# A change to a kernel

A Trainium2 kernel in raw Bass. Each change is traced through the code before it is run; then its result is given, and at the end why.

## The inputs

From the reference program:

~~~python
kernel_name = 'mk_seq_preln_d1_jaxref_r4_d279df'
_drawn_inputs = setup_inputs
def setup_inputs(seed: int=0):
    np.random.seed(seed)
    _w = jnp.asarray
    def _L0_attn_setup():
        import jax, jax.numpy as jnp
        import numpy as np
        N_HEADS = 16
        def _rope_tables(C, d_head):
            i = jnp.arange(d_head // 2, dtype=jnp.float32)
            theta = jnp.power(10000.0, -2.0 * (i - 1.0) / d_head)
            ang = jnp.arange(C, dtype=jnp.float32)[:, None] * theta[None, :]
            return (jnp.cos(ang), jnp.sin(ang))
        def _rotate(t, cos, sin):
            te, to = (t[..., 0::2], t[..., 1::2])
            re = te * cos - to * sin
            ro = te * sin + to * cos
            return jnp.stack([re, ro], axis=-1).reshape(t.shape)
        key = jax.random.key(seed)
        k1, k2, k3 = jax.random.split(key, 3)
        B, C, D = (2, 512, 256)
        x = jax.random.normal(k1, (B, C, D), dtype=jnp.float32)
        Wqkv = jax.random.normal(k2, (D, 3 * D), dtype=jnp.float32) * 0.02
        Wout = jax.random.normal(k3, (D, D), dtype=jnp.float32) * 0.02
        bout = jnp.zeros((D,), dtype=jnp.float32)
        return {'x': x, 'Wqkv': Wqkv, 'Wout': Wout, 'bout': bout}
    _L0_attn_in = _L0_attn_setup()
    def _L0_ffn_setup():
        import jax, jax.numpy as jnp
        import numpy as np
        D_MODEL = 256
        EXPERT_DIM = 128
        N_EXPERTS = 8
        TOP_K = 2
        def _sq_relu(h):
            return jnp.square(jax.nn.relu(h))
        key = jax.random.key(seed)
        ks = jax.random.split(key, 6)
        s = 0.02
        x = jax.random.normal(ks[0], (2, 512, D_MODEL), dtype=jnp.float32)
        Ws1 = jax.random.normal(ks[1], (D_MODEL, EXPERT_DIM), dtype=jnp.float32) * s
        Ws2 = jax.random.normal(ks[2], (EXPERT_DIM, D_MODEL), dtype=jnp.float32) * s
        W1 = jax.random.normal(ks[3], (N_EXPERTS, D_MODEL, EXPERT_DIM), dtype=jnp.float32) * s
        W2 = jax.random.normal(ks[4], (N_EXPERTS, EXPERT_DIM, D_MODEL), dtype=jnp.float32) * s
        Wr = jax.random.normal(ks[5], (D_MODEL, N_EXPERTS), dtype=jnp.float32) * s
        return {'x': x, 'Ws1': Ws1, 'Ws2': Ws2, 'W1': W1, 'W2': W2, 'Wr': Wr}
    _L0_ffn_in = _L0_ffn_setup()
    _d = {'L0_attn_x': _L0_attn_in['x'], 'L0_attn_Wqkv': _L0_attn_in['Wqkv'], 'L0_attn_Wout': _L0_attn_in['Wout'], 'L0_attn_bout': _L0_attn_in['bout'], 'L0_ffn_Ws1': _L0_ffn_in['Ws1'], 'L0_ffn_Ws2': _L0_ffn_in['Ws2'], 'L0_ffn_W1': _L0_ffn_in['W1'], 'L0_ffn_W2': _L0_ffn_in['W2'], 'L0_ffn_Wr': _L0_ffn_in['Wr']}
    _x0 = _d['L0_attn_x']
    _d['L0_attn_x'] = jax.random.normal(jax.random.fold_in(jax.random.key(seed), 1), (8, 1024, 256), dtype=_x0.dtype)
    del _x0
    return _d
def setup_inputs(seed=0):
    import zlib
    import numpy as np
    out = dict(_drawn_inputs(seed))
    spreads = {'L0_attn_bout': (0.0, 0.1)}
    factors = {}
    for name, (base, spread) in spreads.items():
        noise = np.random.default_rng([zlib.crc32(name.encode()), seed]).standard_normal(out[name].shape)
        drawn = base * np.exp(spread * noise) if base else spread * noise
        out[name] = jnp.asarray(drawn.astype(out[name].dtype))
    for name, factor in factors.items():
        out[name] = (out[name] * factor).astype(out[name].dtype)
    return out
~~~

## The kernel

This version passes the check below. Parts that the changes do not touch are left out, as marked.

~~~python
import concourse.bass as bass
from concourse import mybir
from contextlib import ExitStack
import numpy as np
F32 = mybir.dt.float32
BF16 = mybir.dt.bfloat16
I32 = mybir.dt.int32
ALU = mybir.AluOpType
ACT = mybir.ActivationFunctionType
AXIS_X = mybir.AxisListType.X
B, C, D = 8, 1024, 256
H, DH = 16, 16
HG = 4
G = H // HG
P = 128
NB = C // P
KC = D // P
E, F = 8, 128
HALF = C // 2
PARTS, TERMS = 3, 6
ROWS = TERMS * DH
EPS = 1e-5
SCALE = 1.0 / DH ** 0.5
RING = 3
Q_TERMS = (0, 0, 0, 1, 1, 2)
K_TERMS = (0, 1, 2, 0, 1, 0)
FILLS = 2 * 2 * TERMS
CHUNKS = [
    [(0, 0, 0, 512, 512), (1, 0, 1, 512, 512)],
    [(0, 0, 2, 512, 512), (1, 0, 3, 512, 512)],
    [(0, 0, 4, 512, 512), (1, 0, 7, 896, 128), (1, 128, 5, 640, 384)],
    [(0, 0, 0, 0, 512), (1, 0, 6, 768, 256), (1, 256, 2, 256, 256)],
    [(0, 0, 1, 128, 384), (0, 384, 3, 384, 128)],
]
DIAGONALS = {2: [(0, 2, 512), (640, 1, 0)], 3: [(0, 2, 512), (768, 1, 0)], 4: [(0, 2, 384)]}
MASKS = {c: len(d) * HG for c, d in DIAGONALS.items()}
MASKS_UNIT = sum(MASKS.values())
def unit_steps():
    steps, dens = [], [("den", j, i) for j in range(HG) for i in range(NB)]
    for c, count in zip(range(5), (7, 7, 6, 6, 6)):
        steps += [("num", c, j) for j in (range(HG) if c < 4 else range(0, HG, 2))]
        steps += [dens.pop(0) for _ in range(count)]
    return steps
STEPS = unit_steps()
NSTEP = len(STEPS)
LAST_STEP = {c: max(s for s, x in enumerate(STEPS) if x[:2] == ("num", c)) for c in range(5)}
FIRST_DEN = next(s for s, x in enumerate(STEPS) if x[0] == "den")
PIECES = [(0, 0), (0, 1), (1, 0), (1, 1), (2, 0), (2, 1), (2, 2), (3, 1), (3, 0), (3, 2), (4, 0), (4, 1)]
PV_STEPS = [
    (6, 11, 21, 22, 30, 32, 34, 39, 42, 43, 47, 49),
    (8, 10, 16, 22, 32, 33, 36, 39, 42, 43, 47, 49),
    (8, 10, 16, 20, 30, 32, 34, 39, 42, 43, 47, 49),
    (7, 10, 17, 20, 30, 32, 37, 39, 42, 43, 47, 49),
]
PV_AT = [dict(zip(steps, PIECES)) for steps in PV_STEPS]
CHUNK_END = [(0, 1), (1, 1), (2, 2), (3, 2), (4, 1)]
Y_FIRST, Y_LAST = [(0, 0), (3, 0)], [(3, 1), (4, 1)]
TAKE_Y = [42, 41, 40, 41]
LOW_LAG = 3
RECIPROCALS = 27
SIDE = [
    {0: ("v", 0), 4: ("v", 1), 9: ("qk", 0), 13: ("v", 2), 16: ("qk", 1), 19: ("qk", 2), 26: ("qk", 3),
     28: ("v", 3)},
    {0: ("qk", 0), 7: ("qk", 1), 11: ("qk", 2), 18: ("qk", 3), 24: ("norm", 0), 26: ("norm", 1),
     28: ("acc", 0), 29: ("acc", 1), 35: ("acc", 2), 38: ("acc", 3)},
    {0: ("qk", 0), 5: ("t2", 0), 7: ("qk", 1), 8: ("t2", 1), 11: ("qk", 2), 15: ("t2", 2), 17: ("qk", 3),
     19: ("t2", 3), 24: ("route", 0), 25: ("route", 1), 28: ("norm", 0), 31: ("norm", 1), 35: ("acc", 0),
     37: ("acc", 1), 39: ("route", 2), 41: ("acc", 2), 44: ("acc", 3)},
    {0: ("xt", 0), 3: ("xt", 1), 5: ("xt", 2), 8: ("xt", 3), 11: ("qk", 0), 16: ("ffn", 0), 18: ("qk", 1),
     21: ("ffn", 1), 23: ("qk", 2), 28: ("ffn", 2), 31: ("qk", 3), 34: ("ffn", 3), 36: ("ffn", 4),
     38: ("ffn", 5), 41: ("ffn", 6), 45: ("ffn", 7)},
]
IN_TWO = {("v", 0), ("v", 1), ("v", 2), ("v", 3), ("qk", 0), ("qk", 2)}
FFN = [("up", 0), ("up", 1), ("down", 0), ("up", 2), ("down", 1), ("up", 3), ("down", 2), ("down", 3)]
PAIR_OF = {1: 1, 2: 0}
LAST_TILES = [("route", 0), ("ffn", 0), ("ffn", 1), ("route", 1), ("ffn", 2), ("ffn", 3), ("route", 2),
              ("ffn", 4), ("ffn", 5), ("ffn", 6), ("ffn", 7)]
TILES = {"v": 4, "xt": 4, "qk": 4 * G, "norm": 4, "acc": 8, "t2": 4, "route": 3, "ffn": 8, "gen": 12 * E}
STATS2 = (1, 44)
STATS1 = {(1, 47): 0, (2, 7): 1, (2, 11): 2, (2, 14): 3, (2, 48): 4}
COPY = (1, 44)
GAP = (2, 36)
BRANCH = (3, 10)
def runs(kind, g, first, last):
    if first and (kind in ("t2", "route", "ffn") or kind in ("norm", "acc") and PAIR_OF[g] == 1):
        return False
    return not (last and (kind == "xt" or kind == "qk" and g == G - 1))
def block(nc, x, w_qkv, w_out, b_out, ws1, ws2, w1, w2, wr, cos_in, sin_in, out):
    x_v = x.rearrange("b (n p) d -> b p n d", p=P)
    out_v = out.rearrange("b (n p) d -> b p n d", p=P)
    scratch = nc.dram_tensor("qk_parts", (2, PARTS, 2, DH * HG, C), BF16, kind="Internal").ap()
    with ExitStack() as ctx:
        def sb(name, shape, dt=F32):
            return ctx.enter_context(nc.sbuf_tensor(name, shape, dt))
        def ps(name, shape):
            return ctx.enter_context(nc.psum_tensor(name, shape, F32))
        def sem(name):
            return ctx.enter_context(nc.semaphore(name))
        stack = sb("stack", [P, 2, 2, 2, HG * C], BF16)
        probs = sb("probs", [P, 2, HG, C])
        x_in = sb("x_in", [P, NB, D])
        xn = sb("xn", [P, 2, 2, D])
# ... lines 103 to 122 left out
        rot = sb("rot", [P, HALF])
        den = sb("den", [P, 2, NB, HG])
        rden = sb("rden", [P, NB, 2, HG])
        spread = [rest[:, :], rot[:, :]]
        stats = sb("stats", [P, NB, 6])
# ... lines 128 to 138 left out
        weight = sb("weight", [P, NB])
        prob = sb("prob", [P, NB, E])
        routed = sb("routed", [1, 1])
        routed_i = sb("routed_i", [1, 1], I32)
        gate = sb("gate", [P, 2 * P])
        w1_now = sb("w1_now", [P, KC, F])
        w2_now = sb("w2_now", [P, D])
        scores = ps("scores", [P, RING, 2 * HALF])
        y_ps = ps("y_ps", [P, HALF])
        side = ps("side", [P, HALF])[:, :]
        loaded = sem("loaded")
        tables_loaded = sem("tables_loaded")
        more_loaded = sem("more_loaded")
        consts = sem("consts")
        weights_ready = sem("weights_ready")
        x_loaded = sem("x_loaded")
        plain_sent = sem("plain_sent")
        rot_sent = sem("rot_sent")
        stacked = [sem("stacked0"), sem("stacked1")]
        out_sent = sem("out_sent")
        scores_ready = sem("scores_ready")
        exp_done = sem("exp_done")
        masked = sem("masked")
        chunk_used = sem("chunk_used")
        y_ready = sem("y_ready")
        y_taken = sem("y_taken")
        spread_ready = sem("spread_ready")
        den_used = sem("den_used")
        full = {k: sem(f"{k}_full") for k in TILES}
        taken = {k: sem(f"{k}_taken") for k in TILES}
        xn_ready = sem("xn_ready")
        xn2_ready = sem("xn2_ready")
        raw_ready = sem("raw_ready")
        middle_ready = sem("middle_ready")
        low_ready = sem("low_ready")
        x_acc_used = sem("x_acc_used")
        x_copied = sem("x_copied")
# ... lines 176 to 184 left out
        MORE_LOADS = 13
        held = {e: sem(f"held_{e}") for e in ("sp", "pool", "pe", "dve")}
        def at1(b, per, k):
            return b * per + k + 1
        def score_tile(n):
            return scores[:, n % RING, :]
        def bank(n):
            n %= 2 * RING
            return scores[:, n // 2, n % 2 * HALF:(n % 2 + 1) * HALF]
        def at(b, per, k):
            return b * per + k
        stage = probs[:, 0, 0, 0:KC * 2 * D].rearrange("p (k n) -> p k n", k=KC)
        @program.sync
        def _(sp):
            w_qkv_v = w_qkv.rearrange("(k p) n -> p k n", p=P)
            sp.dma_start(x_in[:, :, :], x_v[0]).then_inc(x_loaded, 16)
            sp.dma_start(stage, w_qkv_v[:, :, 0:2 * D]).then_inc(loaded, 16)
            sp.dma_start(cos_sb[:, :], cos_in).then_inc(tables_loaded, 16)
            sp.dma_start(sin_sb[:, :], sin_in).then_inc(tables_loaded, 16)
            sp.dma_start(w_v[:, :, :], w_qkv_v[:, :, 2 * D:3 * D]).then_inc(more_loaded, 16)
            wo_v = w_out.rearrange("(p a j d) n -> a j d p n", p=2, a=2, j=HG)
            for a in range(2):
                for j in range(HG):
                    sp.dma_start(w_o[32 * j + DH * a:32 * j + DH * (a + 1), :, :], wo_v[a, j]).then_inc(more_loaded, 16)
            sp.dma_start(bias[:, :], b_out.rearrange("(a n) -> a n", a=1).to_broadcast([P, D])).then_inc(more_loaded, 16)
            sp.dma_start(ws1_sb[:, :, :], ws1.rearrange("(k p) f -> p k f", p=P)).then_inc(more_loaded, 16)
            sp.dma_start(ws2_sb[:, :], ws2).then_inc(more_loaded, 16)
            sp.dma_start(wr_sb[:, :, 0:E], wr.rearrange("(k p) e -> p k e", p=P)).then_inc(more_loaded, 16)
            def send_parts(b, g, outs=None):
                parity = g % 2
                if not (isinstance(b, int) and b == 0 and g == 0):
                    sp.wait_ge(stacked[1 - parity], at(b, 2 * FILLS * 16, (g + parity) // 2 * FILLS * 16))
                    sp.sem_inc(held["sp"], 1)
                for half in range(2):
                    for kind, sent in ((0, plain_sent), (1, rot_sent)):
                        sp.wait_ge(low_ready, at(b, 16, 4 * g + 2 * half + kind + 1))
                        sp.sem_inc(held["sp"], 1)
                        sp.dma_start(scratch[kind, :, :, :, half * HALF:(half + 1) * HALF].rearrange("c s r t -> (s r) c t"),
                                     parts[:, kind, :, :]).then_inc(sent, 16)
                        if half == 1:
                            if kind == 0 and not (isinstance(b, int) and b == 0 and g < 2):
                                sp.wait_ge(scores_ready, at(b, G * NSTEP, (g - 1) * NSTEP))
                                sp.sem_inc(held["sp"], 1)
                            fill_stacks(b, g, kind, sent)
                    if outs is not None:
                        send_out(outs, half)
            def fill_stacks(b, g, kind, sent):
                parity = g % 2
                sp.wait_ge(sent, at(b, 8 * 16, 2 * 16 * (g + 1)))
                sp.sem_inc(held["sp"], 1)
                src = scratch[kind].rearrange("c s (d h) t -> c s d (h t)", h=HG)
                for a, terms in enumerate((Q_TERMS, K_TERMS)):
                    for term, part in enumerate(terms):
                        sp.dma_start(stack[term:ROWS:TERMS, parity, kind, a, :], src[part, a]).then_inc(stacked[parity], 16)
            def batch(b, first, last):
                for g in range(G):
                    if g < G - 1:
                        send_parts(b, g + 1)
                    elif not last:
                        send_parts(b + 1, 0, None if first else b - 1)
                    if g == 1 and not last:
                        sp.wait_ge(x_copied, at(b, 1, 1))
                        sp.sem_inc(held["sp"], 1)
                        sp.dma_start(x_in[:, :, :], x_v[b + 1]).then_inc(x_loaded, 16)
                if not first:
                    for pair in range(0 if last else 2, G):
                        send_out(b - 1, pair)
            def send_out(b, g):
                sp.wait_ge(out_ready, at(b, G, g + 1))
                sp.sem_inc(held["sp"], 1)
                sp.dma_start(out_v[b][:, 2 * g:2 * g + 2, :], x_mid[:, 2 * g:2 * g + 2, :]).then_inc(out_sent, 16)
            sp.sem_inc(out_sent, 1)
            send_parts(0, 0)
            batch(0, True, False)
            with sp.Fori(1, B - 1) as b:
                batch(b, False, False)
            batch(B - 1, False, True)
            sp.wait_ge(taken["gen"], at1(B - 1, TILES["gen"], TILES["gen"]))
            for g in range(G):
                send_out(B - 1, g)
            sp.wait_ge(out_sent, at1(B, 16 * G, 0))
        @program.gpsimd
        def _(pool):
            nc.gpsimd.memset(ones[:, :], 1.0).then_inc(consts, 1)
# ... lines 269 to 272 left out
            pool.wait_ge(consts, 5)
            swap_v = swap[:, :].rearrange("p (u w v) -> p w u v", w=2, v=HG)
            for w in range(2):
                nc.gpsimd.affine_select(out=swap_v[:, w], in_=swap_v[:, w], compare_op=ALU.not_equal, fill=1.0,
                                        base=-HG * (1 - w), pattern=[[-2 * HG, P // (2 * HG)], [-1, HG]],
                                        channel_multiplier=1).then_inc(consts, 1)
            nc.gpsimd.affine_select(out=ident[:, :], in_=ident[:, :], compare_op=ALU.not_equal, fill=1.0, base=0,
                                    pattern=[[-1, P]], channel_multiplier=1).then_inc(consts, 1)
            def mask(b, g, c):
                for j in range(HG):
                    step = LAST_STEP[c] - (HG - 1 - j if c < 4 else 1 - j // 2)
                    pool.wait_ge(exp_done, at(b, G * NSTEP, g * NSTEP + step + 1))
                    pool.sem_inc(held["pool"], 1)
                    for col, n, stride in DIAGONALS[c]:
                        p = probs[:, (5 * g + c) % 2, j, :]
# ... lines 288 to 301 left out
            def load_experts(b):
                pool.wait_ge(routed_ready, at(b, 1, 1))
                pool.sem_inc(held["pool"], 1)
                count = pool.value_load(routed_i[0:1, 0:1], min_val=0, max_val=C)
                with pool.If(count > 0):
                    with pool.Fori(0, E) as e:
                        pool.wait_ge(taken["gen"], at1(b, TILES["gen"], 0) + e * 12)
                        pool.sem_inc(held["pool"], 1)
                        pool.dma_start(w1_now[:, :, :], w1[bass.ds(e, 1)].rearrange("e (k p) f -> p (e k) f", p=P)
                                       ).then_inc(expert_loaded, 16)
                        pool.dma_start(w2_now[:, :], w2[bass.ds(e, 1)].rearrange("e f d -> f (e d)")
                                       ).then_inc(expert_loaded, 16)
                with pool.Else():
                    pool.sem_inc(expert_loaded, 32 * E)
            def batch(b, first, last):
                for g in range(G):
                    for s in range(NSTEP):
                        if (g, s) == COPY:
                            if not first:
                                pool.wait_ge(x_acc_used, at(b, 1, 0))
                            else:
                                pool.wait_ge(x_loaded, 16)
                            nc.gpsimd.tensor_tensor(x_acc[:, :, :], x_in[:, :, :],
                                                    bias[:, :].unsqueeze(1).to_broadcast([P, NB, D]), ALU.add
                                                    ).then_inc(x_copied, 1)
                        for c in DIAGONALS:
                            if s == LAST_STEP[c] + 1:
                                mask(b, g, c)
                        kind, t = SIDE[g].get(s - LOW_LAG, ("none", 0))
                        if kind == "qk" and runs("qk", g, first, last):
                            b1, g1 = (b, g + 1) if g < G - 1 else (b + 1, 0)
                            low_part(b1, g1, t)
                        if (g, s) == BRANCH and not first:
                            load_experts(b - 1)
# ... lines 336 to 354 left out
            def batch(b, first):
                for g in range(G):
                    for s, step in enumerate(STEPS):
                        act_step(b, first, g, s, step)
                        if (g, s) == GAP and not first:
                            exp_gap(b - 1)
# ... lines 361 to 390 left out
        def _(pe):
            pe.wait_ge(consts, 8)
            def scores_step(b, first, g, s, step):
                n = g * NSTEP + s
                if n >= RING:
                    pe.wait_ge(exp_done, at(b, G * NSTEP, n - RING + 1))
                elif not first:
                    user = max(m for m in range(G * NSTEP) if m % RING == n)
                    pe.wait_ge(exp_done, at(b - 1, G * NSTEP, user + 1))
                tile = score_tile(n)
                q, k = (stack[0:ROWS, g % 2, 0 if step[0] == "den" else 1, a, :].rearrange("p (h t) -> p h t", h=HG)
                        for a in (0, 1))
                if step[0] == "den":
                    _, j, i = step
                    for half in range(2):
                        mm = nc.tensor.matmul(tile[:, half * HALF:(half + 1) * HALF], q[:, j, i * P:(i + 1) * P],
                                              k[:, j, half * HALF:(half + 1) * HALF], start=True, stop=True)
                else:
                    _, c, j = step
                    for h in ((j,) if c < 4 else (j, j + 1)):
                        for bank, col, i, q0, n in CHUNKS[c]:
                            col += (bank + h - j) * HALF
                            mm = nc.tensor.matmul(tile[:, col:col + n], k[:, h, i * P:(i + 1) * P], q[:, h, q0:q0 + n],
                                                  start=True, stop=True)
                mm.then_inc(scores_ready, 1)
            def heads_step(b, first, g, s):
                piece = PV_AT[g][s]
                c = piece[0]
                bank, col, i, q0, n = CHUNKS[c][piece[1]]
                col += bank * HALF
                if piece in Y_FIRST and not (first and g == 0 and c == 0):
                    pe.wait_ge(y_taken, at(b, 2 * G, 2 * g + Y_FIRST.index(piece)))
                if g == 0:
                    pe.wait_ge(taken["v"], at(b, 4, i // 2 + 1))
                if c in MASKS:
                    done = sum(m for k, m in MASKS.items() if k <= c)
                    pe.wait_ge(masked, at(b, G * MASKS_UNIT, g * MASKS_UNIT + done))
                else:
                    pe.wait_ge(exp_done, at(b, G * NSTEP, g * NSTEP + LAST_STEP[c] + 1))
                o0 = q0 % HALF
                for j in range(HG):
                    h = g * HG + j
                    mm = nc.tensor.matmul(y_ps[32 * j:32 * j + 32, o0:o0 + n], v_sb[:, i, h, :, :],
                                          probs[:, (5 * g + c) % 2, j, col:col + n], start=piece in Y_FIRST, stop=piece in Y_LAST,
                                          tile_position=(0, 32 * j), skip_group_check=True)
                if piece in CHUNK_END:
                    mm.then_inc(chunk_used, 1)
                elif piece in Y_LAST:
                    mm.then_inc(y_ready, 1)
# ... lines 440 to 445 left out
            def xt_tile(b, t, side=side):
                pe.wait_ge(xn_ready, at(b, 4, t + 1))
                for k in range(KC):
                    for i in range(2):
                        mm = nc.tensor.transpose(side[:, (2 * k + i) * P:(2 * k + i + 1) * P], xn[:, t % 2, i, k * P:(k + 1) * P],
                                                 ident[:, :])
                mm.then_inc(full["xt"], 1)
            def qk_tile(b, g, t, k, side=side):
                half = t // 2
                if t % 2 == 0:
                    if t == 0 and k == 0 and g == 0:
                        pe.wait_ge(taken["xt"], at(b, 4, 4))
                    mm = nc.tensor.matmul(side, w_qk[:, k, g, :], xnt[:, k, half * HALF:(half + 1) * HALF],
                                          start=k == 0, stop=k == KC - 1)
                    if k == 0:
                        return
                else:
                    pe.wait_ge(low_ready, at(b, 16, 4 * g + t))
                    for i in range(PARTS):
                        mm = nc.tensor.matmul(side, swap[:, :], parts[:, 0, i, :], start=i == 0, stop=i == PARTS - 1)
                mm.then_inc(full["qk"], 1)
            def norm_tile(b, pair, t, side=side):
                pe.wait_ge(spread_ready, at(b, 4, 2 * pair + t + 1))
                for i in range(NB // 2):
                    mm = nc.tensor.transpose(side[:, i * P:(i + 1) * P], spread[t][:, i * P:(i + 1) * P], ident[:, :])
                mm.then_inc(full["norm"], 1)
            def acc_tile(b, pair, t, side=side):
                if t == 0:
                    pe.wait_ge(taken["norm"], at(b, 4, 2 * pair + 2))
                for i in range(2):
                    mm = nc.tensor.matmul(side[:, i * D:(i + 1) * D], y_sb[:, pair, (2 * t + i) * P:(2 * t + i + 1) * P],
                                          w_o[:, pair, :], start=True, stop=True)
                mm.then_inc(full["acc"], 1)
            def t2_tile(b, t, side=side):
                pe.wait_ge(xn2_ready, at(b, 4, t + 1))
                for k in range(KC):
                    for i in range(2):
                        mm = nc.tensor.transpose(side[:, (2 * k + i) * P:(2 * k + i + 1) * P], xn[:, t % 2, i, k * P:(k + 1) * P],
                                                 ident[:, :])
                mm.then_inc(full["t2"], 1)
            def route_tile(b, t, side=side):
                if t == 0:
                    pe.wait_ge(taken["t2"], at(b, 4, 4))
                    for k in range(KC):
                        for j in range(4):
# ... lines 491 to 493 left out
                elif t == 1:
                    pe.wait_ge(taken["route"], at(b, TILES["route"], 1))
                    for i in range(2):
                        mm = nc.tensor.transpose(side[:, i * P:(i + 1) * P], logits_t[:, i * P:(i + 1) * P], ident[:, :])
                else:
                    pe.wait_ge(weight_ready, at(b, 1, 1))
                    mm = nc.tensor.matmul(side[:, 0:NB], ones[:, :], weight[:, :], start=True, stop=True)
                mm.then_inc(full["route"], 1)
            def ffn_tile(b, t, side=side):
                what, pair = FFN[t]
                if what == "up":
                    for k in range(KC):
                        mm = nc.tensor.matmul(side[:, 0:2 * P], ws1_sb[:, k, :], xn2t[:, k, 2 * pair * P:2 * (pair + 1) * P],
                                              start=k == 0, stop=k == KC - 1)
                else:
                    pe.wait_ge(hidden_ready, at(b, 4, pair + 1))
                    for i in range(2):
                        mm = nc.tensor.matmul(side[:, i * D:(i + 1) * D], hidden2[:, pair % 2, i * P:(i + 1) * P], ws2_sb[:, :],
                                              start=True, stop=True)
                mm.then_inc(full["ffn"], 1)
            def experts(b):
                pe.wait_ge(routed_ready, at(b, 1, 1))
                pe.sem_inc(held["pe"], 1)
                count = pe.value_load(routed_i[0:1, 0:1], min_val=0, max_val=C)
                with pe.If(count > 0):
                    with pe.Fori(0, E) as e:
                        base = at1(b, TILES["gen"], 0) + e * 12
                        pe.wait_ge(expert_loaded, at(b, 32 * E, 32) + e * 32)
                        pe.sem_inc(held["pe"], 1)
                        for pair in range(4):
                            pe.wait_ge(gate_ready, at(b, 4 * E, pair + 1) + e * 4)
                            pe.wait_ge(taken["gen"], base + 3 * pair)
                            for i in range(2):
                                mm = nc.tensor.transpose(side[:, i * P:(i + 1) * P], gate[:, i * P:(i + 1) * P], ident[:, :])
                            mm.then_inc(full["gen"], 1)
                            pe.wait_ge(taken["gen"], base + (3 * pair + 1))
                            for k in range(KC):
                                mm = nc.tensor.matmul(side[:, 0:2 * P], w1_now[:, k, :], xn2t[:, k, 2 * pair * P:2 * (pair + 1) * P],
                                                      start=k == 0, stop=k == KC - 1)
                            mm.then_inc(full["gen"], 1)
                            pe.wait_ge(taken["gen"], base + (3 * pair + 2))
                            for i in range(2):
                                mm = nc.tensor.matmul(side[:, i * D:(i + 1) * D], hidden[:, i * P:(i + 1) * P], w2_now[:, :],
                                                      start=True, stop=True)
                            mm.then_inc(full["gen"], 1)
                with pe.Else():
                    pe.sem_inc(full["gen"], TILES["gen"])
            def tile_of(b, g, kind, t):
                if kind == "qk":
                    return (b, 4 * (g + 1) + t) if g < G - 1 else (b + 1, t)
                if kind in ("norm", "acc"):
                    pair = PAIR_OF[g]
                    return b - pair, TILES[kind] // 2 * pair + t
                return (b if kind == "v" else b + 1 if kind == "xt" else b - 1), t
            def side_step(b, first, last, g, s, before):
                second = (s - 1) in SIDE[g] and SIDE[g][s - 1] in IN_TWO
                if not second and s not in SIDE[g]:
                    return before
                kind, t = SIDE[g][s - 1 if second else s]
                if not runs(kind, g, first, last):
                    return before
                bb, n = tile_of(b, g, kind, t)
                if not second:
                    for k0, b0, n0 in before:
                        pe.wait_ge(taken[k0], (at1 if k0 in ("ffn", "gen") else at)(b0, TILES[k0], n0 + 1))
                if kind == "v":
                    v_tile(bb, t, int(second))
                elif kind == "xt":
                    xt_tile(bb, t)
                elif kind == "qk":
                    qk_tile(bb, n // 4, t, int(second))
                elif kind == "norm":
                    norm_tile(bb, n // 2, t)
                elif kind == "acc":
                    acc_tile(bb, n // 4, t)
                elif kind == "t2":
                    t2_tile(bb, t)
                elif kind == "route":
                    route_tile(bb, t)
                else:
                    ffn_tile(bb, t)
                return [(kind, bb, n)]
            def batch(b, first, last):
                before = [("qk", b, 3)] + ([] if first else [("ffn", b - 2, TILES["ffn"] - 1)])
                for g in range(G):
                    parity = g % 2
                    pe.wait_ge(stacked[parity], at(b, 2 * FILLS * 16, (g // 2 + 1) * FILLS * 16))
                    for s, step in enumerate(STEPS):
                        scores_step(b, first, g, s, step)
                        if s in PV_AT[g]:
                            heads_step(b, first, g, s)
                        before = side_step(b, first, last, g, s, before)
                        if (g, s) == BRANCH and not first:
                            for k0, b0, n0 in before:
                                pe.wait_ge(taken[k0], at(b0, TILES[k0], n0 + 1))
                            experts(b - 1)
                            before = before + [("gen", b - 1, TILES["gen"] - 1)]
            for t in range(4):
                xt_tile(0, t, bank(t))
            pe.wait_ge(weights_ready, 1)
            for t in range(4):
                for k in range(KC if t % 2 == 0 else 1):
                    qk_tile(0, 0, t, k, bank(4 + t))
            pe.wait_ge(more_loaded, 16 * MORE_LOADS)
            batch(0, True, False)
            with pe.Fori(1, B - 1) as b:
                batch(b, False, False)
            batch(B - 1, False, True)
            last = B - 1
            for t in range(2):
                norm_tile(last, 1, t, bank(t))
            for t in range(4):
                acc_tile(last, 1, t, bank(2 + t))
            for t in range(4):
                t2_tile(last, t, bank(t))
            pe.wait_ge(taken["t2"], at(last, 4, 4))
            for n, (kind, t) in enumerate(LAST_TILES):
                if n >= 4:
                    k0, t0 = LAST_TILES[n - 4]
                    pe.wait_ge(taken[k0], (at1 if k0 == "ffn" else at)(last, TILES[k0], t0 + 1))
                (route_tile if kind == "route" else ffn_tile)(last, t, bank(n % 4))
            pe.wait_ge(taken["ffn"], at1(last - 1, TILES["ffn"], TILES["ffn"]))
            experts(last)
        @program.vector
        def _(dve):
            def settle():
                dve.drain()
            def inverse_root(n, var, result):
                v, a, y = (r[:, 0:n] for r in root)
                nc.vector.tensor_scalar(v, var, EPS, None, ALU.add)
                settle()
                nc.vector.tensor_scalar(a.bitcast(I32), v.bitcast(I32), 1, None, ALU.logical_shift_right)
                settle()
                nc.vector.tensor_scalar(y.bitcast(I32), a.bitcast(I32), -1.0, float(0x5f3759df), ALU.mult, ALU.add)
# ... lines 628 to 650 left out
            def v_tile(b, first, t):
                if t == 0 and not first:
                    dve.wait_ge(chunk_used, at(b, 5 * G, 0))
                dve.wait_ge(full["v"], at(b, 4, t + 1))
                for a in range(2):
                    src = side.rearrange("p (i q a c) -> p i q a c", i=2, a=2, c=HG * DH)[:, :, :, a, :]
                    for i in range(2):
                        last = nc.vector.tensor_copy(
                            v_sb[:, 2 * t + i, :, a, :].rearrange("p (q a h) d -> p q a h d", a=2, h=HG)[:, :, a],
                            src[:, i].rearrange("p q (h d) -> p q h d", d=DH))
                last.then_inc(taken["v"], 1)
            def xt_tile(b, t, side=side):
                dve.wait_ge(full["xt"], at(b, 4, t + 1))
                nc.vector.tensor_copy(xnt[:, :, 2 * t * P:(2 * t + 2) * P], side.rearrange("p (k n) -> p k n", k=KC)
                                      ).then_inc(taken["xt"], 1)
                if t < 2:
                    layernorm(x_in, 0, t + 2, xn_ready)
# ... lines 668 to 674 left out
            def qk_tile(b, g, t, very_first, side=side):
                half = t // 2
                cols = slice(half * HALF, (half + 1) * HALF)
                dve.wait_ge(full["qk"], at(b, 16, 4 * g + t + 1))
                if not (very_first and half == 0):
                    dve.wait_ge((plain_sent, rot_sent)[t % 2], at(b, 8 * 16, 16 * (2 * g + half)))
                if t % 2 == 0:
                    if not (very_first and t == 0):
                        dve.wait_ge(low_ready, at(b, 16, 4 * g + t))
                    nc.vector.tensor_copy(raw[:, :], side).then_inc(taken["qk"], 1)
                    dve.drain().then_inc(raw_ready, 1)
                    split(0, raw[:, :])
                    middle(0)
                else:
                    dve.wait_ge(low_ready, at(b, 16, 4 * g + t))
                    nc.vector.tensor_tensor(rest[:, :], side, sin_sb[:, cols], ALU.mult).then_inc(taken["qk"], 1)
                    settle()
                    nc.vector.tensor_tensor(rot[:, :], rot[:, :], rest[:, :], ALU.add)
                    settle()
                    split(1, rot[:, :])
                    middle(1)
# ... lines 696 to 719 left out
            def norm_tile(b, pair, t, side=side):
                dve.wait_ge(full["norm"], at(b, 4, 2 * pair + t + 1))
                y = y_sb[:, pair, (1 - t) * HALF:(2 - t) * HALF]
                nc.vector.tensor_tensor(y, side, y, ALU.mult).then_inc(taken["norm"], 1)
            def acc_tile(b, pair, t, side=side):
                if pair == 0 and t == 0:
# ... lines 726 to 728 left out
                blocks = slice(2 * t, 2 * t + 2)
                dve.wait_ge(full["acc"], at(b, 8, 4 * pair + t + 1))
                src = side.rearrange("p (i d) -> p i d", i=2)
                into = x_mid if pair else x_acc
                nc.vector.tensor_tensor(into[:, blocks, :], src, x_acc[:, blocks, :], ALU.add).then_inc(taken["acc"], 1)
                if pair:
                    if t == 3:
# ... lines 736 to 739 left out
            def t2_tile(b, t, side=side):
                dve.wait_ge(full["t2"], at(b, 4, t + 1))
                nc.vector.tensor_copy(xn2t[:, :, 2 * t * P:(2 * t + 2) * P], side.rearrange("p (k n) -> p k n", k=KC)
                                      ).then_inc(taken["t2"], 1)
                if t < 2:
                    layernorm(x_mid, 1, t + 2, xn2_ready)
            def route_tile(b, t, side=side):
                dve.wait_ge(full["route"], at(b, TILES["route"], t + 1))
                if t == 0:
                    nc.vector.tensor_copy(logits_t[:, :], side[:, 0:2 * P]).then_inc(taken["route"], 1)
                elif t == 1:
                    nc.vector.tensor_copy(logits[:, :, :].rearrange("p (j i) e -> p i j e", i=2),
                                          side[:, 0:2 * P].rearrange("p (i j e) -> p i j e", i=2, j=4)[:, :, :, 0:E]
                                          ).then_inc(taken["route"], 1)
                else:
                    nc.vector.tensor_reduce(routed[:, :], side[0:1, 0:NB], AXIS_X, ALU.add).then_inc(taken["route"], 1)
                    settle()
                    nc.vector.tensor_copy(routed_i[:, :], routed[:, :]).then_inc(routed_ready, 1)
                if t == 1:
# ... lines 759 to 762 left out
                    nc.vector.tensor_tensor(gap[:, :], top[:, :, 1], top[:, :, 0], ALU.subtract).then_inc(gap_ready, 1)
            def route(b):
                dve.wait_ge(gap_exped, at(b, 1, 1))
                nc.vector.tensor_scalar(weight[:, :], gap_exp[:, :], 1.0, None, ALU.add)
                settle()
                nc.vector.reciprocal(weight[:, :], weight[:, :])
                settle()
                nc.vector.tensor_scalar(weight[:, :], weight[:, :], 1.0, None, ALU.is_ge).then_inc(weight_ready, 1)
            def ffn_tile(b, t, side=side):
                what, pair = FFN[t]
                dve.wait_ge(full["ffn"], at(b, TILES["ffn"], t + 1))
                if what == "up":
                    h = hidden2[:, pair % 2, :]
                    nc.vector.tensor_scalar(h, side[:, 0:2 * P], 0.0, None, ALU.max).then_inc(taken["ffn"], 1)
                    settle()
                    nc.vector.tensor_tensor(h, h, h, ALU.mult).then_inc(hidden_ready, 1)
                else:
                    y = x_mid[:, 2 * pair:2 * pair + 2, :]
                    nc.vector.tensor_tensor(y, side.rearrange("p (i d) -> p i d", i=2), y, ALU.add
                                            ).then_inc(taken["ffn"], 1)
                    dve.drain().then_inc(out_ready, 1)
            def experts(b):
                dve.wait_ge(routed_ready, at(b, 1, 1))
                dve.sem_inc(held["dve"], 1)
                count = dve.value_load(routed_i[0:1, 0:1], min_val=0, max_val=C)
                with dve.If(count > 0):
                    for i in range(NB):
                        nc.vector.tensor_scalar(prob[:, i, :], logits[:, i, :], top[:, i, 0:1], weight[:, i:i + 1],
                                                ALU.is_equal, ALU.mult)
                    settle()
                    with dve.Fori(0, E) as e:
                        base = at(b, TILES["gen"], 0) + e * 12
                        for pair in range(4):
                            for i in range(2):
                                last = nc.vector.tensor_copy(gate[:, i * P:(i + 1) * P],
                                                             prob[:, 2 * pair + i, bass.ds(e, 1)].to_broadcast([P, P]))
                            last.then_inc(gate_ready, 1)
                            settle()
                            dve.wait_ge(full["gen"], base + (3 * pair + 1))
                            nc.vector.tensor_copy(gate[:, :], side[:, 0:2 * P]).then_inc(taken["gen"], 1)
                            settle()
                            dve.wait_ge(full["gen"], base + (3 * pair + 2))
                            nc.vector.scalar_tensor_tensor(hidden2[:, 0, :], side[:, 0:2 * P], 0.0, gate[:, :], ALU.max, ALU.mult)
                            settle()
                            nc.vector.tensor_tensor(hidden[:, :], hidden2[:, 0, :], hidden2[:, 0, :], ALU.mult
                                                    ).then_inc(taken["gen"], 1)
                            dve.wait_ge(full["gen"], base + (3 * pair + 3))
                            x = x_mid[:, 2 * pair:2 * pair + 2, :]
                            nc.vector.tensor_tensor(x, side.rearrange("p (i d) -> p i d", i=2), x, ALU.add
                                                    ).then_inc(taken["gen"], 1)
                            settle()
                with dve.Else():
                    dve.sem_inc(taken["gen"], TILES["gen"])
                    dve.sem_inc(gate_ready, 4 * E)
                settle()
            def batch(b, first, last):
                for g in range(G):
                    b0, g0 = (b, g - 1) if g else (b - 1, G - 1)
                    for s in range(NSTEP):
                        kind, t = SIDE[g].get(s, ("none", 0))
                        if not runs(kind, g, first, last):
                            kind = "none"
                        if kind == "norm" and t == 0:
                            if g == 2:
                                reciprocals(b0, g0)
                            spread_reciprocals(at(b, 16, 12 if g == 1 else 16))
                        if s == RECIPROCALS and g != 2 and not (first and g == 0):
                            reciprocals(b0, g0)
                        if (g, s) == STATS2 and not first:
                            layernorm_stats(1)
                            for t0 in range(2):
                                layernorm(x_mid, 1, t0, xn2_ready)
                        if (g, s) in STATS1 and not last:
                            t0 = STATS1[g, s]
                            if t0 == 0:
                                dve.wait_ge(x_loaded, at(b, 16, 32))
                            if t0 < 4:
                                block_stats(x_in, t0)
                            else:
                                layernorm_stats(0)
                                for t0 in range(2):
                                    layernorm(x_in, 0, t0, xn_ready)
                        if s == TAKE_Y[g]:
                            take_y(b, g, 0)
                        if kind == "v":
                            v_tile(b, first, t)
                        elif kind == "xt":
                            xt_tile(b + 1, t)
                        elif kind == "qk":
                            b1, g1 = (b, g + 1) if g < G - 1 else (b + 1, 0)
                            qk_tile(b1, g1, t, False)
                        elif kind == "norm":
                            norm_tile(b - PAIR_OF[g], PAIR_OF[g], t)
                        elif kind == "acc":
                            acc_tile(b - PAIR_OF[g], PAIR_OF[g], t)
                        elif kind == "t2":
                            t2_tile(b - 1, t)
                        elif kind == "route":
                            if t == 2:
                                route(b - 1)
                            route_tile(b - 1, t)
                        elif kind == "ffn":
                            ffn_tile(b - 1, t)
                        if (g, s) == BRANCH and not first:
                            experts(b - 1)
                    take_y(b, g, 1)
            dve.sem_inc(taken["ffn"], 1)
# ... lines 870 to 900 left out
                (route_tile if kind == "route" else ffn_tile)(last_b, t, bank(n % 4))
            experts(last_b)
_INS = ['L0_attn_x', 'L0_attn_Wqkv', 'L0_attn_Wout', 'L0_attn_bout', 'L0_ffn_Ws1', 'L0_ffn_Ws2', 'L0_ffn_W1',
# ... lines 904 to 912 left out
def kernel(**inputs):
# ... lines 914 to 919 left out
    for name in _INS:
        a = _np.ascontiguousarray(inputs[name])
        arrays[f"in_{name}"] = a
        args.append(nc.dram_tensor(f"in_{name}", a.shape, _mybir.dt.from_np(a.dtype), kind="ExternalInput").ap())
    for name, a in zip(("cos", "sin"), rope_tables()):
        arrays[f"in_{name}"] = a
        args.append(nc.dram_tensor(f"in_{name}", a.shape, _mybir.dt.from_np(a.dtype), kind="ExternalInput").ap())
    args.append(nc.dram_tensor("out_0", (B, C, D), _mybir.dt.float32, kind="ExternalOutput").ap())
# ... lines 928 to 931 left out
~~~

## The check

Each version is built for the chip and then run in the instruction-level simulator with its race detector on. The run must end, and the outputs must be finite and agree with the reference within bounds. A version can fail by a data race, a semaphore race, a deadlock, NaN or inf, wrong values, a read of memory that it has not written, or a refusal by the build. The simulator fills memory that was never written with NaN and refuses most reads of bytes that still belong to an earlier tile. The race detector takes semaphore waits and drains, with what follows from them, as order. Queue order serves between TensorE's matmuls and transposes, except in the row-tile case below; on another engine it does not order a compute instruction's write after an earlier compute instruction's read, whatever the distance. It also counts as data races, when nothing orders them, two engines on one PSUM bank and 32-partition quadrant, reads included; two matmuls from different row tiles of one tiling mode into one bank and quadrant; and two Pool instructions in which different Q7 cores both read or both write the same 16 partitions, the cores being counted from each operand's start partition. A wait on an engine's compute instruction covers its earlier compute instructions. Most reads of SBUF or PSUM bytes last written under another tensor's name are refused, padding included.

## Change 1, to the kernel above

~~~diff
--- before.py
+++ after.py
@@ -24,7 +24,7 @@
 RING = 3
 Q_TERMS = (0, 0, 0, 1, 1, 2)
 K_TERMS = (0, 1, 2, 0, 1, 0)
-FILLS = 2 * 2 * TERMS
+FILLS = 2 * TERMS
 CHUNKS = [
     [(0, 0, 0, 512, 512), (1, 0, 1, 512, 512)],
     [(0, 0, 2, 512, 512), (1, 0, 3, 512, 512)],
@@ -37,20 +37,21 @@
 MASKS_UNIT = sum(MASKS.values())
 def unit_steps():
     steps, dens = [], [("den", j, i) for j in range(HG) for i in range(NB)]
-    for c, count in zip(range(5), (7, 7, 6, 6, 6)):
-        steps += [("num", c, j) for j in (range(HG) if c < 4 else range(0, HG, 2))]
+    for chunks, count in zip(((), (0, 1), (2,), (3,), (4,)), (7, 7, 6, 6, 6)):
+        steps += [("num", c, j) for c in chunks for j in (range(HG) if c < 4 else range(0, HG, 2))]
         steps += [dens.pop(0) for _ in range(count)]
     return steps
 STEPS = unit_steps()
 NSTEP = len(STEPS)
 LAST_STEP = {c: max(s for s, x in enumerate(STEPS) if x[:2] == ("num", c)) for c in range(5)}
 FIRST_DEN = next(s for s, x in enumerate(STEPS) if x[0] == "den")
+FIRST_NUM = next(s for s, x in enumerate(STEPS) if x[0] == "num")
 PIECES = [(0, 0), (0, 1), (1, 0), (1, 1), (2, 0), (2, 1), (2, 2), (3, 1), (3, 0), (3, 2), (4, 0), (4, 1)]
 PV_STEPS = [
-    (6, 11, 21, 22, 30, 32, 34, 39, 42, 43, 47, 49),
-    (8, 10, 16, 22, 32, 33, 36, 39, 42, 43, 47, 49),
-    (8, 10, 16, 20, 30, 32, 34, 39, 42, 43, 47, 49),
-    (7, 10, 17, 20, 30, 32, 37, 39, 42, 43, 47, 49),
+    (13, 16, 19, 22, 30, 32, 34, 39, 42, 43, 47, 49),
+    (13, 15, 17, 22, 32, 33, 36, 39, 42, 43, 47, 49),
+    (13, 14, 17, 20, 30, 32, 34, 39, 42, 43, 47, 49),
+    (13, 14, 19, 21, 31, 32, 34, 40, 42, 43, 47, 49),
 ]
 PV_AT = [dict(zip(steps, PIECES)) for steps in PV_STEPS]
 CHUNK_END = [(0, 1), (1, 1), (2, 2), (3, 2), (4, 1)]
@@ -59,16 +60,15 @@
 LOW_LAG = 3
 RECIPROCALS = 27
 SIDE = [
-    {0: ("v", 0), 4: ("v", 1), 9: ("qk", 0), 13: ("v", 2), 16: ("qk", 1), 19: ("qk", 2), 26: ("qk", 3),
-     28: ("v", 3)},
-    {0: ("qk", 0), 7: ("qk", 1), 11: ("qk", 2), 18: ("qk", 3), 24: ("norm", 0), 26: ("norm", 1),
+    {0: ("qk", 0), 3: ("v", 0), 6: ("v", 1), 9: ("qk", 1), 11: ("qk", 2), 14: ("v", 2), 17: ("qk", 3), 20: ("v", 3)},
+    {0: ("qk", 0), 8: ("qk", 1), 11: ("qk", 2), 18: ("qk", 3), 24: ("norm", 0), 26: ("norm", 1),
      28: ("acc", 0), 29: ("acc", 1), 35: ("acc", 2), 38: ("acc", 3)},
-    {0: ("qk", 0), 5: ("t2", 0), 7: ("qk", 1), 8: ("t2", 1), 11: ("qk", 2), 15: ("t2", 2), 17: ("qk", 3),
-     19: ("t2", 3), 24: ("route", 0), 25: ("route", 1), 28: ("norm", 0), 31: ("norm", 1), 35: ("acc", 0),
+    {0: ("qk", 0), 4: ("t2", 0), 7: ("qk", 1), 9: ("t2", 1), 11: ("qk", 2), 15: ("t2", 2), 19: ("qk", 3),
+     21: ("t2", 3), 25: ("route", 0), 26: ("route", 1), 29: ("norm", 0), 31: ("norm", 1), 35: ("acc", 0),
      37: ("acc", 1), 39: ("route", 2), 41: ("acc", 2), 44: ("acc", 3)},
-    {0: ("xt", 0), 3: ("xt", 1), 5: ("xt", 2), 8: ("xt", 3), 11: ("qk", 0), 16: ("ffn", 0), 18: ("qk", 1),
-     21: ("ffn", 1), 23: ("qk", 2), 28: ("ffn", 2), 31: ("qk", 3), 34: ("ffn", 3), 36: ("ffn", 4),
-     38: ("ffn", 5), 41: ("ffn", 6), 45: ("ffn", 7)},
+    {0: ("xt", 0), 2: ("xt", 1), 5: ("xt", 2), 7: ("xt", 3), 9: ("qk", 0), 12: ("ffn", 0), 15: ("qk", 1),
+     17: ("qk", 2), 20: ("ffn", 1), 22: ("ffn", 2), 24: ("qk", 3), 27: ("ffn", 3), 30: ("ffn", 4),
+     33: ("ffn", 5), 36: ("ffn", 6), 39: ("ffn", 7)},
 ]
 IN_TWO = {("v", 0), ("v", 1), ("v", 2), ("v", 3), ("qk", 0), ("qk", 2)}
 FFN = [("up", 0), ("up", 1), ("down", 0), ("up", 2), ("down", 1), ("up", 3), ("down", 2), ("down", 3)]
@@ -154,7 +154,8 @@
         x_loaded = sem("x_loaded")
         plain_sent = sem("plain_sent")
         rot_sent = sem("rot_sent")
-        stacked = [sem("stacked0"), sem("stacked1")]
+        plain_stacked = [sem("plain_stacked0"), sem("plain_stacked1")]
+        rot_stacked = [sem("rot_stacked0"), sem("rot_stacked1")]
         out_sent = sem("out_sent")
         scores_ready = sem("scores_ready")
         exp_done = sem("exp_done")
@@ -210,13 +211,13 @@
             sp.dma_start(ws1_sb[:, :, :], ws1.rearrange("(k p) f -> p k f", p=P)).then_inc(more_loaded, 16)
             sp.dma_start(ws2_sb[:, :], ws2).then_inc(more_loaded, 16)
             sp.dma_start(wr_sb[:, :, 0:E], wr.rearrange("(k p) e -> p k e", p=P)).then_inc(more_loaded, 16)
-            def send_parts(b, g, outs=None):
+            def send_parts(b, g):
                 parity = g % 2
-                if not (isinstance(b, int) and b == 0 and g == 0):
-                    sp.wait_ge(stacked[1 - parity], at(b, 2 * FILLS * 16, (g + parity) // 2 * FILLS * 16))
-                    sp.sem_inc(held["sp"], 1)
                 for half in range(2):
-                    for kind, sent in ((0, plain_sent), (1, rot_sent)):
+                    for kind, sent, stacked in ((0, plain_sent, plain_stacked), (1, rot_sent, rot_stacked)):
+                        if half == 0 and not (isinstance(b, int) and b == 0 and g == 0):
+                            sp.wait_ge(stacked[1 - parity], at(b, 2 * FILLS * 16, (g + parity) // 2 * FILLS * 16))
+                            sp.sem_inc(held["sp"], 1)
                         sp.wait_ge(low_ready, at(b, 16, 4 * g + 2 * half + kind + 1))
                         sp.sem_inc(held["sp"], 1)
                         sp.dma_start(scratch[kind, :, :, :, half * HALF:(half + 1) * HALF].rearrange("c s r t -> (s r) c t"),
@@ -225,10 +226,8 @@
                             if kind == 0 and not (isinstance(b, int) and b == 0 and g < 2):
                                 sp.wait_ge(scores_ready, at(b, G * NSTEP, (g - 1) * NSTEP))
                                 sp.sem_inc(held["sp"], 1)
-                            fill_stacks(b, g, kind, sent)
-                    if outs is not None:
-                        send_out(outs, half)
-            def fill_stacks(b, g, kind, sent):
+                            fill_stacks(b, g, kind, sent, stacked)
+            def fill_stacks(b, g, kind, sent, stacked):
                 parity = g % 2
                 sp.wait_ge(sent, at(b, 8 * 16, 2 * 16 * (g + 1)))
                 sp.sem_inc(held["sp"], 1)
@@ -241,13 +240,13 @@
                     if g < G - 1:
                         send_parts(b, g + 1)
                     elif not last:
-                        send_parts(b + 1, 0, None if first else b - 1)
+                        send_parts(b + 1, 0)
                     if g == 1 and not last:
                         sp.wait_ge(x_copied, at(b, 1, 1))
                         sp.sem_inc(held["sp"], 1)
                         sp.dma_start(x_in[:, :, :], x_v[b + 1]).then_inc(x_loaded, 16)
                 if not first:
-                    for pair in range(0 if last else 2, G):
+                    for pair in range(G):
                         send_out(b - 1, pair)
             def send_out(b, g):
                 sp.wait_ge(out_ready, at(b, G, g + 1))
@@ -511,11 +510,14 @@
                         mm = nc.tensor.matmul(side[:, i * D:(i + 1) * D], hidden2[:, pair % 2, i * P:(i + 1) * P], ws2_sb[:, :],
                                               start=True, stop=True)
                 mm.then_inc(full["ffn"], 1)
-            def experts(b):
+            def experts(b, before=()):
                 pe.wait_ge(routed_ready, at(b, 1, 1))
                 pe.sem_inc(held["pe"], 1)
                 count = pe.value_load(routed_i[0:1, 0:1], min_val=0, max_val=C)
                 with pe.If(count > 0):
+                    for k0, b0, n0 in before:
+                        pe.wait_ge(taken[k0], at(b0, TILES[k0], n0 + 1))
+                        pe.sem_inc(held["pe"], 1)
                     with pe.Fori(0, E) as e:
                         base = at1(b, TILES["gen"], 0) + e * 12
                         pe.wait_ge(expert_loaded, at(b, 32 * E, 32) + e * 32)
@@ -577,16 +579,17 @@
                 before = [("qk", b, 3)] + ([] if first else [("ffn", b - 2, TILES["ffn"] - 1)])
                 for g in range(G):
                     parity = g % 2
-                    pe.wait_ge(stacked[parity], at(b, 2 * FILLS * 16, (g // 2 + 1) * FILLS * 16))
                     for s, step in enumerate(STEPS):
+                        if s == FIRST_DEN:
+                            pe.wait_ge(plain_stacked[parity], at(b, 2 * FILLS * 16, (g // 2 + 1) * FILLS * 16))
+                        if s == FIRST_NUM:
+                            pe.wait_ge(rot_stacked[parity], at(b, 2 * FILLS * 16, (g // 2 + 1) * FILLS * 16))
                         scores_step(b, first, g, s, step)
                         if s in PV_AT[g]:
                             heads_step(b, first, g, s)
                         before = side_step(b, first, last, g, s, before)
                         if (g, s) == BRANCH and not first:
-                            for k0, b0, n0 in before:
-                                pe.wait_ge(taken[k0], at(b0, TILES[k0], n0 + 1))
-                            experts(b - 1)
+                            experts(b - 1, before)
                             before = before + [("gen", b - 1, TILES["gen"] - 1)]
             for t in range(4):
                 xt_tile(0, t, bank(t))
~~~

### Trace

1. The diff, in order.
- `FILLS` goes from 24 to 12, the count per kind now.
- `unit_steps` puts 7 dens first, then chunks 0 and 1. `FIRST_NUM` is new. `PV_STEPS` and `SIDE` are retimed.
- `stacked` (2 semaphores) becomes `plain_stacked` and `rot_stacked` (4).
- `send_parts` waits per kind before the half 0 write to `scratch`, and no longer sends outputs. `fill_stacks` takes the semaphore list.
- The SP `batch` sends all four pairs of `b - 1` at its end.
- `experts` on PE takes `before` and waits on it inside the If, with `held["pe"]` increments.
- The PE `batch` wait on `stacked[parity]` before step 0 becomes a plain wait at `FIRST_DEN` and a rot wait at `FIRST_NUM`.

2. Steps by hand: dens 0-6, chunk 0 at 7-10, chunk 1 at 11-14, dens 15-21, chunk 2 at 22-25, dens 26-31, chunk 3 at 32-35, dens 36-41, chunk 4 at 42-43, dens 44-49. That is 50 steps and 32 dens. `LAST_STEP` is 10, 14, 25, 35, 43; `FIRST_DEN` is 0, `FIRST_NUM` is 7.

3. Do the semaphore counts match? One kind fills 2 x 6 = 12 DMAs of 16, so 192 per group and 384 per batch and parity. `at(b, 2 * FILLS * 16, (g // 2 + 1) * FILLS * 16)` gives 192 at b=0, g=0, 384 at g=2, and 576 at b=1, g=0. SP at g=1 waits 192 on parity 0, at g=2 192 on parity 1, at g=3 384 on parity 0. At b=1, g=0 it waits 384 on parity 1. All are full totals, and the next increments of one semaphore come only after `scores_ready` for the group that waited. The counts agree.

4. Can `scratch` be overwritten while fills read it? The half 0 write of kind k follows the wait on that kind's previous fills, and the kinds occupy separate regions. Half 1 is issued later. Closed.

5. Can `stack` be overwritten early? The plain fill waits `scores_ready` at `(g - 1) * NSTEP`, so group g-2 is complete. The rot fill is issued later by the same SP sequencer, behind that wait. Dens read kind 0 and nums read kind 1, matching the two PE waits.

6. PV timing. Piece (0, 0) at s=13 needs `exp_done` 11, and the scores step 13 already waited for 11. Piece (1, 0) at 14 in groups 2 and 3? There index 1 is (0, 1); (1, 0) falls at 17 or 19 and needs 15, which is met. Chunk 0 is released at 14-16, ahead of chunk 2 at 22; chunk 1 at 20-22, ahead of 32; chunk 2 at 34-36, ahead of 42. (3, 1) at 39 or 40 precedes `TAKE_Y` at 40-42, and (3, 0) comes at 42. No cycle appears. The waits in `act_step` are left out.

7. V tiles at 3, 6, 14, 20: piece (0, 1) needs one taken, (1, 0) two, (2, 0) at 30 three, (2, 1) four. All are issued earlier. Each `IN_TWO` tile has step s+1 free in `SIDE`: 0/1, 3/4, 6/7, 11/12, 14/15, 20/21 in group 0, 0/1 and 11/12 in groups 1 and 2, 9/10 and 17/18 in group 3.

8. Does the branch at (3, 10) hang? `before` is now `("qk", b + 1, 0)`. The second half of qk 0 is issued at PE s=10, before the branch; DVE takes it at s=9, before its own `experts`. That DVE tile needs `low_ready` at `at(b + 1, 16, 0)`, supplied by Pool in group 2 at s=22, before Pool enters `load_experts`. In the Else path the next side tile still waits on both entries of `before`. Closed.

9. Do late outputs block anything? SP waits `out_ready` from ffn 7 at DVE s=39 of group 3. Afterwards it serves the next batch's group 1, whose sends DVE first needs at s=11 of group 0. The total on `out_sent` is unchanged. The out wait inside `acc_tile` is left out.

10. The removed wait before step 0 also guarded the prologue. Which banks does the prologue leave in use? `qk_tile(0, 0, t, k, bank(4 + t))` uses `bank(4)`, `bank(5)`, `bank(6)`, `bank(7)`. With `n %= 2 * RING`, that is banks 4, 5, 0, 1 of `scores`. So t=2 lies in bank 0 and t=3 in bank 1, `scores[:, 0, HALF:]`.

11. Who next writes them? Step 0 of batch 0 is `("den", 0, 0)` with `score_tile(0)` = `scores[:, 0, :]`. Its loop over `half` writes banks 0 and 1 on all partitions. With n=0 and `first` true, `scores_step` has no wait of its own.

12. What used to order this? The old wait needed 24 fills, rot ones included. A rot fill follows `rot_sent` 32, whose half 1 send follows `low_ready` 4, produced after DVE processed t=3, whose `tensor_tensor(rest, side, sin_sb, ALU.mult)` reads bank 1.

13. What orders it now? PE waits `plain_stacked[0]` at 192. SP issues those fills after `plain_sent` 32, whose half 1 send waits `low_ready` at 0 + 2 + 0 + 1 = 3. That covers DVE's copy of t=2 out of bank 0, but not t=3. DVE starts t=3 only after `full["qk"]` 4, `rot_sent` 16 and `low_ready` 3, and its read signals `taken["qk"]` 4.

14. Is `taken["qk"]` 4 waited elsewhere in time? `before = [("qk", b, 3)]` is consumed in `side_step` at s=0, which stands after `scores_step` in the loop. PE's prologue waits are `low_ready` 3 for t=3, `weights_ready`, `taken["xt"]`, `consts` and `more_loaded`; none follows DVE's read of t=3. The rot wait stands only at s=7. The hidden DVE prologue cannot add a PE wait.

15. Hence the step 0 matmul for `half` = 1 and DVE's read of bank 1 are unordered. The Trainium skill's PSUM page says that TensorE writing and VectorE reading one bank and quadrant must be guarded by a semaphore, and that the hardware does not arbitrate. The twelve fill DMAs probably make DVE finish first in time, so values would likely be right, but the detector takes only waits and drains as order.

16. The later batches are free of this, since `exp_done` guards their reuse of the ring. Steps 1 and 2 write banks 2-5, whose tiles (xt 2 and 3, qk 0 and 1) are covered by `taken["xt"]` 4 and `low_ready`. Nothing else was found, and the fault in batch 0 is met at the very first scores step. The forecast is a data race on PSUM bank 1 of `scores`.

Verdict before the run: it fails with a data race (chance of passing: 5 in 100).

### Result

The version failed with a data race.

~~~text
PsumBankConflict: PSUM bank conflict (core 0): PE WRITE(scores) and the earlier DVE READ(scores) both use PSUM bank 1, partitions 0-31, and nothing orders them: the earlier instruction is DVE instruction #54 and engine PE is only synchronized with DVE instructions through #53.
Prior Instruction I-7465 : DVE TensorTensor wait:S[low_ready]>=3 out=[dt.float32@rest_set:[[512, 128], [1, 512]]] in=[dt.float32@scores_set+512:[[3072, 128], [1, 512]], dt.float32@sin_sb_set+512:[[1024, 128], [1, 512]]] op=AluOpType.mult  update:S[qk_taken]++1
Current Instruction I-3086 :  PE Matmult out=[dt.float32@scores_set+512:[[3072, 128], [1, 512]]] in=[dt.bfloat16@stack_set+4608:[[32768, 96], [1, 512]], dt.bfloat16@stack_set:[[32768, 96], [1, 128]]] start_tensor_calc=True stop_tensor_calc=True tile_size=(128, 128) tile_position=(0, 0)  update:S[scores_ready]++1
~~~

## Trying a fix

Steps 10 to 15 found this. PE Matmult I-3086, the half 1 write of step 0 at `scores_set+512`, meets DVE TensorTensor I-7465 (instruction #54), which reads prologue tile t=3 there. PE is ordered only through #53; the missing signal is that read's `qk_taken`, count 4, due before `batch(0, True, False)`.

~~~diff
--- before.py
+++ after.py
@@ -598,4 +598,5 @@
                 for k in range(KC if t % 2 == 0 else 1):
                     qk_tile(0, 0, t, k, bank(4 + t))
+            pe.wait_ge(taken["qk"], 4)
             pe.wait_ge(more_loaded, 16 * MORE_LOADS)
             batch(0, True, False)
~~~

The fourth `taken["qk"]` increment sits on the reported read, so the wait orders bank 1 before step 0 and keeps the split plain and rot waits. DVE's t=3 needs only `full["qk"]` 4, `rot_sent` 16 and `low_ready` 3, none of which needs a later PE instruction, so no cycle arises. The side step already waits for the same count. The main risk is a second fault in the retimed schedule, perhaps involving left-out ACT or Pool lines. Chance of passing: 82 in 100.

The patched version passed the check.

The run confirms that the added wait orders DVE's read of t=3 before step 0, and that no second fault shows in the check; the patched version was not run on a chip. The patch cures the fault. It gives up only the overlap of that read with PE's first scores step of batch 0. By the printed code the same wait for `taken["qk"]` 4 could also stand beside the plain wait at `FIRST_DEN`, only where `first` holds and g == 0; that form was not run.

## Why change 1 failed

The deciding rule stands in the check's text and in the Trainium skill's PSUM page: two engines on one bank and quadrant need an order. The page says that an overlap raises an error and that colliding reads mostly return wrong data.

In the kernel before the change, the single `stacked[parity]` wait for 24 fills gave that order, since it took in the rot fills.

The trace in hindsight. Steps 10 to 13 decided it, with the conclusion of step 14, and they hold. Step 14's list of PE's prologue waits is incomplete: it lacks `xn_ready` 1 to 4 and `low_ready` 1. Both come before PE's t=3 matmuls, so neither can follow DVE's read of t=3. Step 8 gives `before` as `("qk", b + 1, 0)`, which is false for the last batch: there no xt or qk tile runs in group 3, so it is `("acc", b, 3)`, which DVE takes in group 2, before its `experts`.

Recounted and holding: 50 steps, 192 per kind and group, 384 per batch and parity, and the rot send's `low_ready` 4.

Step 6 left the waits in `act_step` open, and step 9 the wait in `acc_tile`. Step 15's timing, "probably make DVE finish first", is a guess that no run shows. The patched version keeps the retiming, the four semaphores, the moved output sends and the branch, so the doubts closed in steps 3 to 9 are settled for the check.

To carry over. When one wait is split by kind or moved later, list every earlier access that it ordered through its whole chain, and see that each still has an order where it needs one. Include prologue tiles that borrow PSUM banks which the first main-loop matmuls overwrite.
